# A change to a kernel

A Trainium2 kernel in raw Bass. Each change is traced through the code before it is run; then its result is given, and at the end why.

## The inputs

The reference program's inputs, by name, type and shape:

~~~text
x: float32 [8, 128, 256]
fside_S2_0: float32 [128]
ctx_2048: float32 [8, 128, 256]
mask_SxS2_bc0: bool [128, 128]
mask_BxS2_bk0: bool [8, 128]
L0_attn_Wq: float32 [256, 256]
L0_attn_Wk: float32 [256, 256]
L0_attn_Wv: float32 [256, 256]
L0_attn_Wo: float32 [256, 256]
L0_attn_bo: float32 [256]
L0_xattn_k: float32 [16, 256]
L0_ffn_shared_w1: float32 [2, 256, 176]
L0_ffn_shared_b1: float32 [2, 176]
L0_ffn_shared_w2: float32 [2, 176, 256]
L0_ffn_shared_b2: float32 [2, 256]
L0_ffn_routed_w1: float32 [16, 256, 176]
L0_ffn_routed_b1: float32 [16, 176]
L0_ffn_routed_w2: float32 [16, 176, 256]
L0_ffn_routed_b2: float32 [16, 256]
L0_ffn_centroids: float32 [16, 256]
L0_ffn_bias: float32 [16]
L1_attn_Wq: float32 [256, 256]
L1_attn_bq: float32 [256]
L1_attn_Wk: float32 [256, 256]
L1_attn_bk: float32 [256]
L1_attn_Wv: float32 [256, 256]
L1_attn_bv: float32 [256]
L1_attn_Wo: float32 [256, 256]
L1_attn_bo: float32 [256]
L1_xattn_Wq: float32 [256, 256]
L1_xattn_bq: float32 [256]
L1_xattn_Wk: float32 [64, 256]
L1_xattn_bk: float32 [64]
L1_xattn_Wv: float32 [64, 256]
L1_xattn_bv: float32 [64]
L1_xattn_Wo: float32 [256, 256]
L1_xattn_bo: float32 [256]
L1_ffn_router_w: float32 [32, 256]
L1_ffn_e_bias: float32 [32]
L1_ffn_W_gate: float32 [32, 256, 128]
L1_ffn_W_up: float32 [32, 256, 128]
L1_ffn_W_down: float32 [32, 128, 256]
L1_ffn_shared_gate: float32 [256, 256]
L1_ffn_shared_up: float32 [256, 256]
L1_ffn_shared_down: float32 [256, 256]
~~~

## The kernel

This version passes the check below. Parts that the changes do not touch are left out, as marked.

~~~python
from contextlib import ExitStack
import concourse.bass as bass
from concourse import mybir
from concourse.alu_op_type import AluOpType as ALU
ACT = mybir.ActivationFunctionType
AX = mybir.AxisListType
F32 = mybir.dt.float32
BF16 = mybir.dt.bfloat16
F16 = mybir.dt.float16
U8 = mybir.dt.uint8
U16 = mybir.dt.uint16
P = 128
B = 8
D = 256
DC = D // P
T = B * P
# ... lines 17 to 20 left out
QUARTER = 32
# ... lines 22 to 34 left out
CAP = -(-5 * T // (4 * E1))
# ... lines 36 to 43 left out
def decoder_kernel(nc, A, out):
    ctx = ExitStack()
    with ctx:
# ... lines 47 to 49 left out
        def S(name):
            if name not in sems:
                sems[name] = ctx.enter_context(nc.semaphore(name))
            return sems[name]
# ... lines 54 to 57 left out
        ctxT = sb("ctxT", [P, DC, T])
# ... lines 59 to 66 left out
        blocks = sb("blocks", [4, 2, P], F16)
        chgroup = sb("chgroup", [P, P])
        before = sb("before", [P, P], BF16)
# ... lines 70 to 94 left out
        R2 = sb("R2", [P, 16384])
# ... lines 96 to 101 left out
        QS = R2[:, 4096:8192].bitcast(F16).rearrange("p (g t) -> p g t", g=8)
        KSa = R1[:, 4096:8192].bitcast(F16).rearrange("p (g t) -> p g t", g=8)
        KSb = R2[:, 8192:12288].bitcast(F16).rearrange("p (g t) -> p g t", g=8)
# ... lines 105 to 163 left out
        VS = VP[:, :].rearrange("p (b h e) -> p b h e", b=B, h=16)
# ... lines 165 to 194 left out
        E2 = [xn[:, 0:6, :].rearrange("p (e w) d -> p e (w d)", e=2), ctxT[:, :, 0:3 * D]]
        gact = ctxT[:, 0, :].rearrange("p (n t) -> p n t", n=2)
        uact = ctxT[:, 1, :].rearrange("p (n t) -> p n t", n=2)
# ... lines 198 to 206 left out
        blocks_scr = nc.dram_tensor("blocks_scr", (2, 4, 8 * T), F16, kind="Internal").ap()
        SELF0 = dict(n="a0", pair=pair0, LM=LMs, H=16, dv=16, upb=2, wt=0, sc=0.25, qb=0, vb=None, ob=0, KS=KSa)
        SELF1 = dict(n="a1", pair=pair1, LM=LMs, H=16, dv=16, upb=2, wt=1, sc=0.25, qb=1, vb=1, ob=2, KS=KSb)
        CROSS = dict(n="ax", LM=LMs, H=32, dv=8, upb=4, wt=0, sc=float(8.0 ** -0.5), qb=2, vb=3, ob=4, KS=KSx)
        ATTENTIONS = [SELF0, SELF1, CROSS]
# ... lines 212 to 219 left out
        FIRST = [(SELF0, 0)]
        SECOND = [(SELF1, 0), (CROSS, CROSS_FROM)]
# ... lines 222 to 237 left out
        def turned_at(run, t):
            c, b = batch_at(run, t, 10)
            if run is FIRST or (c is SELF1 and b < 2):
                return c, b
            c, b = batch_at(run, t, 11)
            return (None, None) if c is SELF1 and b < 2 else (c, b)
# ... lines 244 to 251 left out
        def scores_of(part):
            b0, b1 = PARTS[part]
            first = 256 if part == 0 else b0 * E1
            return PS[:, (7, 0)[part], first:first + (b1 - b0) * E1].rearrange("p (b e) -> p b e", e=E1)
        def ranks_of(part):
            b0, b1 = PARTS[part]
            return PS[:, (5, 6)[part], 0:(b1 - b0) * E1]
        STAGE = {"a0": 0, "a1": 3, "ax": 4}
        QUERIES = {14: [(0, 0)], 15: [(0, 1)], 19: [(1, 0)], 21: [(1, 1)], 23: [(2, 0)], 25: [(2, 1)], 27: [(3, 0)], 29: [(3, 1)]}
        def query_place(q, cc):
            return PS[:, 5, 256:512]
        def unit_heads(c, u):
            if c is CROSS:
                return [(16 * k + 4 * (u % 4) + j, 64 * k + 32 * (u % 4 // 2), 24, 4 * (u % 2) + j)
                        for k in range(2) for j in range(4)]
            return [(8 * (u % 2) + 2 * j + k, 64 * k, 52, 4 * (u % 2) + j) for k in range(2) for j in range(4)]
        def first_products(c, half):
            return (1, 0) if c["n"] == "a1" and half == 0 else (0, 1)
        def key_at(c, idx):
            return idx // 4 if c is CROSS else idx
        def turn_at(run, t, lag):
            c, u = unit_at(run, t, lag)
            if c is CROSS:
                return (c, u, past(c, "t1") + u // 2) if u % 2 else (None, None, None)
            return (c, u, past(c, "t1") + u) if c else (None, None, None)
        def value_ring(c, half):
            return 4 if c["n"] == "a1" else 2
        def turned(stage, b):
            if stage in (1, 4, 5):
                return PS[:, 5, 256:512]
            return bank({0: 6, 2: 4, 3: 2}[stage] + b % 2, 256)
        PIECES = [(e, r, 128 * k, min(CAP - r, 128 * (k + 1) - CAP * e - r), k)
                  for e in range(E1) for k in range(SC) for r in [max(0, 128 * k - CAP * e)]
                  if r < CAP and 128 * (k + 1) > CAP * e]
        def dense(piece):
            e, r, first, n, k = piece
            row = CAP * e + r - first
            return (Yd[row:row + n, k, :],
                    Yp[64 * (e % 2) + r:64 * (e % 2) + r + n, e // GE % 4, e % GE // 2, :])
        def weights_of(e0, e1):
            if e0 < WRING:
                return EW[:, e0:e1, :]
            if e0 < WRING + GE:
                return EV[:, e0 - WRING:e1 - WRING, :]
            if e0 < WRING + 2 * GE:
                at, e = divmod(e0 - WRING - GE, 2)
                return E2[at][:, e:e + e1 - e0, :]
            return EW[:, e0 - WRING - 2 * GE:e1 - WRING - 2 * GE, :]
        def pieces(gr):
            return 16 * sum(p_[0] // GE == gr for p_ in PIECES)
        PLAIN = NS * FF // P
        UNITS = ([(blk, half) for half in range(NH) for blk in range(PLAIN)]
                 + [(blk, half) for blk in range(PLAIN, NB0 - TAIL) for half in range(NH)]
                 + [(blk, half) for half in range(NH) for blk in range(NB0 - TAIL, NB0)])
        N0 = len(UNITS)
        HALF_DONE = [max(i for i in range(N0) if UNITS[i][1] == half) for half in range(NH)]
        BLOCK_DONE = [max(i for i in range(N0) if UNITS[i][0] == blk) for blk in range(NB0)]
        GATED = [i for i in range(N0) if UNITS[i][0] >= PLAIN]
        def block_rows(blk):
            return P if blk < NB0 - 1 else LAST0
        def summed(half, t):
            return PS[:, 4 + 2 * half + t // 2, t % 2 * 256:t % 2 * 256 + 256]
        def gate_rows(i):
            blk = UNITS[i][0]
            first, last = blk * P, min(F0, (blk + 1) * P)
            return [(e, max(first, e * FF) - first, min(last, (e + 1) * FF) - first)
                    for e in range(NE0) if e * FF < last and (e + 1) * FF > first]
        def gates_loaded(n):
            return 16 * sum(len(gate_rows(GATED[k])) for k in range(n % 4, n + 1, 4))
        NGR = E1 // GE
        GS = GE * CAP
        def onehot(engine, b):
            return engine.tensor_tensor(Pm[:, b, :].rearrange("p (e c) -> p e c", e=E1),
                                        vl1[:, b, :].unsqueeze(2).broadcast_to([P, E1, CAP]),
                                        slot_iota[:, :].unsqueeze(1).broadcast_to([P, E1, CAP]), ALU.is_equal)
        block = ctx.enter_context(nc.Block())
        @block.sync
        def _(sp):
            def load(dst, src, sem, **kw):
                sp.dma_start(dst, src, **kw).then_inc(S(sem), 16)
# ... lines 332 to 350 stand in the diff
                dv = c["dv"]
                for half in range(NH):
                    ts = slice(half * HF, (half + 1) * HF)
                    for n, w in enumerate(first_products(c, half)):
                        to = (QS, c["KS"])[w]
                        for cc in range(DC):
                            sp.wait_ge(S("att_qk_hi"), past(c, "qk_hi") + 4 * half + 2 * n + cc + 1)
                            sp.wait_ge(S("att_qk"), past(c, "qk") + 4 * half + 2 * n + cc + 1)
                            for term, part in enumerate(((0, 0, 1), (2, 3, 2))[w]):
                                spread(to[:, :, ts], 64 * cc + dv * term, c["pair"][half][:, part, cc, :], dv,
                                       f"att_stacked{half}")
            def stack_cross(to, src, parts, rows, sem):
                for tile in range(4):
# ... lines 364 to 372 stand in the diff
            load(b2cat[:, :], A["b2"], "b_e0")
            load(m8[:, :], A["masks"], "b_ax")
            for half in range(NH):
                ts = slice(half * HF, (half + 1) * HF)
                sp.wait_ge(S("g0T"), half + 1)
                sp.dma_start(g_scr[:, ts], g0T[:, ts]).then_inc(S("g_parked"), 16)
            sp.wait_ge(S("g_parked"), 16 * NH)
            def gates(n):
                i = GATED[n]
                ts = slice(UNITS[i][1] * HF, (UNITS[i][1] + 1) * HF)
                if n >= 4:
                    sp.wait_ge(S("hg"), n - 3)
                for e, lo, hi in gate_rows(i):
                    sp.dma_start(grow[lo:hi, n % 4, :],
                                 g_scr[e:e + 1, ts].broadcast_to([hi - lo, HF])).then_inc(S(f"grow{n % 4}"), 16)
            for n in range(4):
                gates(n)
            sp.wait_ge(S("att_proj"), B)
            load(WTs[0][:, :, :, :], A["wt_ax"], "w_ax")
# ... lines 392 to 398 stand in the diff
            sp.wait_ge(S("kx_lo"), NH)
            stack_cross(KSx, lambda tile, rows: kx[rows * tile:rows * tile + rows], (0, 1, 0), 16, "kx_stacked")
            def experts(e0, e1):
                gr = e0 // GE
                sp.dma_start(weights_of(e0, e1), A["experts"][:, e0:e1, :]).then_inc(S(f"ew{gr}"), 16)
            experts(0, 4)
            experts(4, 8)
            experts(8, 10)
            for q in range(4):
                ts = slice(q * 256, (q + 1) * 256)
                sp.wait_ge(S("qx_hi"), 2 * (q + 1))
                sp.wait_ge(S("qx_lo"), 2 * (q + 1))
                sp.wait_ge(S("att_st"), past(SELF1, "st") + 2 * SELF1["upb"] * (q + 1))
                stack_cross(QS[:, :, ts], lambda tile, rows: qx[rows * (tile % 2):rows * (tile % 2) + rows, :, tile // 2, ts],
                            (0, 0, 1), 64, f"qx_stacked{q}")
            sp.wait_ge(S("att_proj"), 2 * B)
            load(WTs[1][:, :, :, :], A["wt_s1"], "w_s1")
            sp.wait_ge(S("att_st"), past(CROSS, "st") + 4 * B)
            experts(10, 12)
            experts(12, 16)
            sp.wait_ge(S("gather_ps"), 1)
            sp.wait_ge(S("w3"), 1)
            experts(16, 20)
            sp.wait_ge(S("xh_lo"), split_before(5) + B)
            experts(20, 22)
            sp.wait_ge(S("hs"), NH * DC)
            experts(22, 24)
            for gr in range(NGR):
                if gr + 6 < NGR:
                    sp.wait_ge(S("y_ps"), gr + 1)
                    experts(GE * (gr + 6), GE * (gr + 7))
                sp.wait_ge(S("yp"), gr + 1)
                for p in PIECES:
                    if p[0] // GE == gr and p[0] % 4 != 3:
                        sp.dma_start(*dense(p)).then_inc(S(f"yd{gr}"), 16)
            for b in range(B):
                sp.wait_ge(S("x_updated"), 5 * B + b + 1)
                sp.dma_start(out[:, b, :], X[:, b, :]).then_inc(S("stored"), 16)
            sp.wait_ge(S("stored"), 16 * B)
        @block.gpsimd
        def _(pool):
            chain = [0]
            def link(ins):
                chain[0] += 1
                ins.then_inc(S("pool_chain"), 1)
                pool.wait_ge(S("pool_chain"), chain[0])
            g = nc.gpsimd
            link(g.memset(mhalf[:, :], -0.5))
            def rstd_of(stage, b, n=1):
                pool.wait_ge(S("var_ready"), stage * B + b + n)
                link(g.tensor_scalar(veps[:, b:b + n], mv[:, b:b + n, 1], EPS, None, ALU.add))
                g.tensor_tensor(rstd[:, b:b + n], veps[:, b:b + n], mhalf[:, :].broadcast_to([P, n]),
                                ALU.pow).then_inc(S("rstd"), n)
            def band(t, v, lo, hi, pattern, mult=1, fill0=1.0):
                link(g.memset(v, 1.0))
                link(g.affine_select(out=v, in_=v, compare_op=ALU.is_ge, fill=0.0, base=lo,
                                     pattern=pattern, channel_multiplier=mult))
                return g.affine_select(out=v, in_=v, compare_op=ALU.is_ge, fill=0.0, base=hi,
                                       pattern=[[-s, n] for s, n in pattern], channel_multiplier=-mult)
            link(g.memset(ident[:, :], 0.0))
# ... lines 459 to 466 stand in the diff
            g.affine_select(out=blocks[:, 1, :], in_=blocks[:, 1, :], compare_op=ALU.is_ge, fill=0.0, base=-QUARTER,
                            pattern=[[1, P]], channel_multiplier=-QUARTER).then_inc(S("blocks"), 1)
            def add_row(c, stage, b):
                pool.wait_ge(S("rows"), 16)
                pool.wait_ge(S("ln_done"), stage * B + b + 1)
                g.tensor_tensor(X[:, b, :], X[:, b, :], bbc[:, c["ob"], :], ALU.add).then_inc(S("x_biased"), 1)
            def low_part(stage, b):
                pool.wait_ge(S("xh_hi"), split_before(stage) + b + 1)
                g.tensor_tensor(high_low(stage, b, 1), xn[:, b, :], high_low(stage, b, 0),
                                ALU.subtract).then_inc(S("xh_lo"), 1)
            def weights_low(sem, n, lo, w, hi):
                pool.wait_ge(S(sem + "_hi"), n)
                g.tensor_tensor(lo, w, hi, ALU.subtract).then_inc(S(sem + "_lo"), 1)
            def attention(run):
                for t in steps(run, 11):
                    if run is SECOND and t == 8:
                        weights_low("w16ax", 1, W16ax[:, 1], WTs[0][:, 0], W16ax[:, 0])
                    if run is SECOND and t - CROSS_FROM in (18, 22):
                        w = (t - CROSS_FROM) // 4 - 4
                        weights_low("w16s1", w + 1, W16s1[:, w, 1], WTs[1][:, w], W16s1[:, w, 0])
                    c, b = batch_at(run, t, 10)
                    if c and c is not SELF0:
                        low_part(STAGE[c["n"]] + 1, b)
                    c, u = unit_at(run, t, 0)
                    if c is CROSS:
                        pool.wait_ge(S("xmask"), 2)
                        n = number(c, u)
                        pool.wait_ge(S("att_st"), n - 2)
                        for k in range(2):
                            pool.wait_ge(S("att_mx"), 2 * n + k + 1)
                            g.tensor_tensor(LMs[:, n % 3, 4 * k:4 * k + 4, :],
                                            mx[:, n % 4, 4 * k:4 * k + 4].unsqueeze(2).broadcast_to([P, 4, P]),
                                            xmask[:, u // c["upb"], :].unsqueeze(1).broadcast_to([P, 4, P]),
                                            ALU.subtract).then_inc(S("att_lm"), 1)
                    c, b = batch_at(run, t, 8)
                    if c:
                        rstd_of(STAGE[c["n"]] + 1, b)
                    c, b = batch_at(run, t, 10)
                    if c is SELF1:
                        add_row(CROSS, 4, b)
            for b in range(0, B, 4):
                rstd_of(0, b, 4)
            link(g.memset(identb[:, :], 0.0))
            g.affine_select(out=identb[:, :], in_=identb[:, :], compare_op=ALU.not_equal, fill=1.0, base=0,
                            pattern=[[-1, P]], channel_multiplier=1).then_inc(S("const"), 1)
            pool.wait_ge(S("const"), 1)
            g.tensor_scalar(negidb[:, :], ident[:, :], -1.0, None, ALU.mult).then_inc(S("const"), 1)
            link(g.memset(causal_k[:, :], 0.0))
            link(g.affine_select(out=causal_k[:, :], in_=causal_k[:, :], compare_op=ALU.is_ge, fill=NEG, base=0,
                                 pattern=[[1, P]], channel_multiplier=-1))
            link(g.memset(causal[:, :], 0.0))
            g.affine_select(out=causal[:, :], in_=causal[:, :], compare_op=ALU.is_ge, fill=NEG, base=0,
                            pattern=[[-1, P]], channel_multiplier=1).then_inc(S("const"), 1)
            pool.wait_ge(S("const"), 1)
            g.tensor_copy(identh[:, :], ident[:, :]).then_inc(S("const"), 1)
            band(chgroup, chgroup[:, :].rearrange("p (a i) -> p a i", a=CH), 0, CI - 1,
                 [[-CI, CH], [0, CI]]).then_inc(S("const"), 1)
            link(g.memset(onesb[:, :], 1.0))
            g.affine_select(out=before[:, :], in_=onesb[:, :], compare_op=ALU.is_ge, fill=0.0, base=-1,
                            pattern=[[1, P]], channel_multiplier=-1).then_inc(S("const"), 1)
            g.iota(slot_iota[:, :], pattern=[[1, CAP]], base=-1000, channel_multiplier=0,
                   allow_small_or_imprecise_dtypes=True).then_inc(S("const"), 1)
            for b in range(B):
                add_row(SELF0, 0, b)
            attention(FIRST)
            pool.wait_ge(S("xnT_ready"), 2 * B)
            pool.wait_ge(S("ctxT_loaded"), 16)
            for h in range(CH):
                if h >= 2:
                    pool.wait_ge(S("conv_done"), 2 * (h - 1))
                for m in range(DC):
                    v = xnT[:, m, :].rearrange("p (b c) -> p b c", b=B)[:, :, h * CI:(h + 1) * CI]
                    k = ctxT[:, m, :].rearrange("p (b c) -> p b c", b=B)[:, :, h * CI:(h + 1) * CI]
                    g.tensor_tensor(kv[:, h % 2, m, :].rearrange("p (b j i) -> p b j i", b=B, j=CI),
                                    v.unsqueeze(2).broadcast_to([P, B, CI, CI]),
                                    k.unsqueeze(3).broadcast_to([P, B, CI, CI]),
                                    ALU.mult).then_inc(S("kv_ready"), 1)
                if h % 2 == 0:
                    b = h // 2
                    pool.wait_ge(S("ctx_loaded"), 16)
# ... lines 547 to 584 left out
            for b in range(B):
                add_row(SELF1, 3, b)
# ... lines 587 to 597 left out
            link(g.tensor_tensor(gt1, gt1, rc1.unsqueeze(2).broadcast_to([P, B, E1]), ALU.mult))
# ... lines 599 to 606 left out
        def _(act):
            s = nc.scalar
            chain = [0]
            def link(ins):
                chain[0] += 1
                ins.then_inc(S("act_chain"), 1)
                act.wait_ge(S("act_chain"), chain[0])
# ... lines 614 to 630 left out
            def prepare(c, stage):
                i = 0
                for half in range(NH):
# ... lines 634 to 642 left out
                    if c is SELF1 and half == 0:
# ... lines 644 to 655 left out
            def attention(run):
                for t in steps(run, 13):
# ... lines 658 to 666 left out
                    if c and c is not SELF0:
# ... lines 668 to 719 left out
            act.dma_start(small[:, :], A["small"]).then_inc(S("small"), 16)
            act.dma_start(bbc[:, :, :], A["rows"]).then_inc(S("rows"), 16)
            prepare(SELF0, 0)
# ... lines 723 to 795 left out
            prepare(SELF1, 3)
# ... lines 797 to 839 left out
        def _(dve):
            v = nc.vector
            chain = [0]
            def link(ins):
                chain[0] += 1
                ins.then_inc(S("dve_chain"), 1)
                dve.wait_ge(S("dve_chain"), chain[0])
# ... lines 847 to 871 left out
            def prepare(c, half_done=None):
                dv = c["dv"]
                if c is SELF0:
# ... lines 875 to 878 left out
                for half in range(NH):
# ... lines 880 to 893 left out
                    for b in range(4 * half, 4 * half + 4):
                        dve.wait_ge(S("att_v_ps"), past(c, "v_ps") + b + 1)
                        to = VS[:, b, :, 0:dv]
                        of = bank(4 + b % value_ring(c, half), D).rearrange("p (h e) -> p h e", h=16)
                        if c["vb"] is None:
                            v.tensor_copy(to, of).then_inc(S("att_v"), 1)
                        else:
                            v.tensor_tensor(to, of, bbc[:, c["vb"], :].rearrange("p (h e) -> p h e", h=16),
                                            ALU.add).then_inc(S("att_v"), 1)
            def cross_keys():
# ... lines 904 to 909 left out
                v.tensor_tensor(VX[:, :, :], bank(3).rearrange("p (b e) -> p b e", b=B),
                                bbc[:, 3, 0:64].unsqueeze(1).broadcast_to([P, B, 64]), ALU.add).then_inc(S("vx"), 1)
            def cross_values(part):
# ... lines 913 to 919 left out
                elif part == 2:
                    dve.wait_ge(S("b_ax"), 16)
                    v.tensor_tensor(xmask[:, :, :], mk8[:, :, :],
                                    mq8[:, :].unsqueeze(1).broadcast_to([P, B, P]), ALU.max).then_inc(S("xmask"), 1)
# ... lines 924 to 931 left out
            def attention(run):
                for t in steps(run, 10):
                    c, u, n = turn_at(run, t, 6)
                    if c:
# ... lines 936 to 940 left out
                        if c is CROSS:
                            r = rec[:, n % 2, :]
                            o = bank(7, 2 * P).rearrange("p (x e) -> p x e", x=16)
                            to = att[:, nb % 2, u % 4 // 2 * P:(u % 4 // 2 + 1) * P].rearrange("p (x d) -> p x d", x=16)
                            link(v.reciprocal(r, o[:, :, dv]))
                            v.tensor_tensor(to, o[:, :, 0:dv], r.unsqueeze(2).broadcast_to([P, 16, dv]),
                                            ALU.mult).then_inc(S("att_att"), 1)
                        else:
                            r = rec[:, n % 2, 0:8].rearrange("p (j k) -> p j k", j=4)
                            o = bank(7, 2 * P).rearrange("p (k j e) -> p j k e", j=4, k=2)
                            to = att[:, nb % 2, u % 2 * P:(u % 2 + 1) * P].rearrange("p (j k d) -> p j k d", j=4, k=2)
                            link(v.reciprocal(r, o[:, :, :, dv]))
                            v.tensor_tensor(to, o[:, :, :, 0:dv], r.unsqueeze(3).broadcast_to([P, 4, 2, dv]),
# ... lines 954 to 996 left out
            def pair_scores(part):
# ... lines 998 to 1000 left out
                link(v.tensor_tensor(sb1[:, bs, :], rs1[:, bs, :],
                                     ebias[:, :].unsqueeze(1).broadcast_to([P, b1 - b0, E1]), ALU.add))
# ... lines 1003 to 1023 left out
            def expert_best(part):
# ... lines 1025 to 1027 left out
                link(v.tensor_tensor(mk1[:, bs, 0:E1].rearrange("p b (g k) -> p b g k", g=NG1),
                                     sb1[:, bs].rearrange("p b (g k) -> p b g k", g=NG1),
                                     gmask1[:, bs].unsqueeze(3).broadcast_to([P, b1 - b0, NG1, E1 // NG1]), ALU.mult))
# ... lines 1031 to 1050 left out
            prepare(SELF0)
# ... lines 1052 to 1057 left out
            for h in range(CH):
                for m in range(DC):
                    i = DC * h + m
                    dve.wait_ge(S("conv_done"), i + 1)
                    x1 = ctxT[:, m, :].rearrange("p (b c) -> p b c", b=B)[:, :, h * CI:(h + 1) * CI]
                    z = zb[:, i % 4, :].rearrange("p (b j i) -> p b j i", b=B, j=CI)
                    v.tensor_tensor(z, bank(i % 4).rearrange("p (b j i) -> p b j i", b=B, j=CI),
                                    x1.unsqueeze(2).broadcast_to([P, B, CI, CI]), ALU.mult).then_inc(S("z"), 1)
# ... lines 1066 to 1084 left out
            link(v.tensor_tensor(sc0[:, :, 0:NR], rs0, bias0[:, :].unsqueeze(1).broadcast_to([P, B, NR]), ALU.add))
# ... lines 1086 to 1099 left out
            v.tensor_tensor(gf0[:, :, NS:NE0], gv0, gr0.unsqueeze(2).broadcast_to([P, B, NR]),
# ... lines 1101 to 1141 left out
            prepare(SELF1, half_done)
# ... lines 1143 to 1167 left out
            for hb in range(2):
                dve.wait_ge(S("wslot_ps"), hb + 1)
                for k in range(5):
                    ins = v.tensor_tensor(wprod[:, k, :, :],
                                          PS[:, 6 + hb, k * 96:(k + 1) * 96].rearrange("p (s e) -> p s e", s=3),
                                          slot_of[:, 5 * hb + k, :].unsqueeze(1).broadcast_to([P, 3, E1]), ALU.mult)
# ... lines 1174 to 1198 left out
        def _(pe):
# ... lines 1200 to 1232 left out
            def prepare(c, stage):
                WT = WTs[c["wt"]]
                def queries_or_keys(half, w):
                        pe.wait_ge(S("xnT_ready"), stage * B + 4 * half + 4)
                        for cc in range(DC):
# ... lines 1238 to 1240 left out
                            if c is SELF0:
# ... lines 1242 to 1248 left out
                def values(half):
                    for b in range(4 * half, 4 * half + 4):
# ... lines 1251 to 1253 left out
                        if c is SELF0:
# ... lines 1255 to 1264 left out
            def cross_keys():
                pe.wait_ge(S("x_updated"), 2 * B)
                for half in range(NH):
                    for dc in range(DC):
                        ins = mm(bank(6 + half, parts=64), wkv[:, 0, dc, :], ctxT[:, dc, half * HF:(half + 1) * HF], dc == 0, dc == 1)
                    ins.then_inc(S("kx_ps"), 1)
            def cross_values(b):
                for dc in range(DC):
                    ins = mm(PS[:, 3, b * 64:(b + 1) * 64], ctxT[:, dc, b * P:(b + 1) * P], wkv[:, 1, dc, :], dc == 0, dc == 1)
# ... lines 1274 to 1281 left out
            def attention(run):
                def operands_ready(c, u):
# ... lines 1284 to 1295 left out
                    if c is not CROSS and u == 0:
                        pe.wait_ge(S("blocked"), 64 * (1 + ATTENTIONS.index(c)))
                def mask(c, u):
                    n = number(c, u)
                    for k in range(2):
                        pe.wait_ge(S("att_mx"), 2 * n + k - 1)
                        mm(bank(k), identb[:, :], xmask[:, u // c["upb"], :].unsqueeze(1).broadcast_to([P, 4, P]), True, False)
                def on_diagonal(i, row, corner):
                    rows = slice(row, row + QUARTER)
                    for first in range(0, P, QUARTER):
                        cols = slice(first, first + QUARTER)
                        ins = mm(PS[cols, i, :].rearrange("p (j w) -> p j w", j=4)[:, :, cols], identb[rows, rows],
                                 corner[rows, rows].unsqueeze(1).broadcast_to([QUARTER, 4, QUARTER]), False, True)
                    return ins
                def later_keys(c, u):
                    for k in range(2):
                        ins = on_diagonal(k, QUARTER * k, causal)
                    ins.then_inc(S("att_s"), 1)
                def later_keys_by_key(c, u):
                    n = number(c, u)
                    for k in range(2):
                        ins = on_diagonal(2 + (2 * n + k) % 3, QUARTER * (2 + k), causal_k)
                    ins.then_inc(S("att_st"), 1)
                def scores(c, u):
                    n = number(c, u)
                    ts = slice(u // c["upb"] * P, (u // c["upb"] + 1) * P)
                    for j in range(4):
                        for k in range(2):
                            if c is not CROSS and j == 0 and n >= 1:
                                pe.wait_ge(S("att_mx"), 2 * n + k - 1)
                            _, row, rows, idx = unit_heads(c, u)[4 * k + j]
                            ins = mm(PS[:, k, j * P:(j + 1) * P], QS[row:row + rows, idx, ts],
                                     c["KS"][row:row + rows, key_at(c, idx), ts], c is not CROSS and j == 0,
# ... lines 1329 to 1331 left out
                def less_max(c, u):
                    n = number(c, u)
                    for k in range(2):
# ... lines 1335 to 1341 left out
                        for j in range(4):
                            most = (LMs[:, n % 3, 4 * k + j, :] if c is CROSS
                                    else mx[:, n % 4, 4 * k + j:4 * k + j + 1].broadcast_to([P, P]))
                            mm(PS[:, 2 + i % 3, j * P:(j + 1) * P], most, negidb[:, :], j == 0, False)
                def scores_by_key(c, u):
                    n = number(c, u)
                    ts = slice(u // c["upb"] * P, (u // c["upb"] + 1) * P)
                    if c is CROSS:
                        for k in range(2):
                            _, row, rows, idx = unit_heads(c, u)[4 * k]
                            ins = mm(bank(2 + (2 * n + k) % 3), KSx[row:row + rows, key_at(c, idx), ts],
                                     QS[row:row + rows, idx:idx + 4, ts], False, True)
                        ins.then_inc(S("att_st"), 1)
                        return
                    for j in range(4):
                        for k in range(2):
                            _, row, rows, idx = unit_heads(c, u)[4 * k + j]
                            mm(PS[:, 2 + (2 * n + k) % 3, j * P:(j + 1) * P], c["KS"][row:row + rows, idx, ts],
                               QS[row:row + rows, idx, ts], False, False)
# ... lines 1361 to 1383 left out
                for t in steps(run, 12):
                    older, of = unit_at(run, t, 2)
                    if older:
                        less_max(older, of)
                    c, u = unit_at(run, t, 0)
                    if older and older is not CROSS:
                        scores_by_key(older, of)
# ... lines 1391 to 1397 left out
                    if older is CROSS:
                        scores_by_key(older, of)
                    elif older:
                        later_keys_by_key(older, of)
# ... lines 1402 to 1485 left out
            turn, queries_or_keys, values = prepare(SELF0, 0)
            for half in range(NH):
                turn(half)
                pe.wait_ge(S("w_a0"), 16)
                for w in first_products(SELF0, half):
# ... lines 1491 to 1494 left out
            pe.wait_ge(S("ctxT_loaded"), 16)
# ... lines 1496 to 1578 left out
            turn, queries_or_keys, values = prepare(SELF1, 3)
# ... lines 1580 to 1594 left out
            pe.wait_ge(S("att_qk"), past(SELF1, "qk") + 2)
            turn(1)
            for w in first_products(SELF1, 1):
# ... lines 1598 to 1706 left out
def lay_out(a):
# ... lines 1708 to 1759 left out
    masks = np.concatenate([np.broadcast_to(mk.reshape(1, B * P), (P, B * P)), mq], axis=1)
    return dict(
        x=a["x"].transpose(1, 0, 2), ctx=a["ctx_2048"].transpose(1, 0, 2),
        ctxT=a["ctx_2048"].reshape(T, DC, P).transpose(2, 1, 0),
# ... lines 1764 to 1788 left out
~~~

## The check

Each version is built for the chip and then run in the instruction-level simulator with its race detector on. The run must end, and the outputs must be finite and agree with the reference within bounds. A version can fail by a data race, a semaphore race, a deadlock, NaN or inf, wrong values, a read of memory that it has not written, or a refusal by the build. The simulator fills memory that was never written with NaN and refuses most reads of bytes that still belong to an earlier tile.

## Change 1, to the kernel above

~~~diff
--- before.py
+++ after.py
@@ -332,19 +332,11 @@
             for b in range(B):
                 load(X[:, b, :], A["x"][:, b, :], f"x_loaded{b}")
             load(WTs[0][:, :, :, :], A["wt_a0"], "w_a0")
-            def later_blocks(c):
-                for which, to in ((0, QS), (1, c["KS"])):
-                    for row in (48, 112):
-                        sp.dma_start(to[row:row + 4, :, :].rearrange("p g t -> p (g t)"),
-                                     blocks_scr[which]).then_inc(S("blocked"), 16)
             sp.wait_ge(S("blocks"), 1)
-            for which in range(2):
-                sp.dma_start(blocks_scr[which].rearrange("p (a t) -> p a t", t=P),
-                             blocks[:, which:which + 1, :].broadcast_to([4, 8 * B, P])).then_inc(S("blocks_parked"), 16)
-            sp.wait_ge(S("blocks_parked"), 32)
-            later_blocks(SELF0)
-            sp.wait_ge(S("w_a0"), 16)
-            load(ctxT[:, :, :], A["ctxT"], "ctxT_loaded")
+            for which, to in ((0, QS), (1, KSa)):
+                for row in (48, 112):
+                    sp.dma_start(to[row:row + 4, :, :].rearrange("p g (b t) -> p (g b) t", b=B),
+                                 blocks[:, which:which + 1, :].broadcast_to([4, 8 * B, P])).then_inc(S("blocked"), 16)
             def spread(to, row, src, dv, sem):
                 sp.dma_start(to[row:row + dv], src).then_inc(S(sem), 16)
             def stack(c):
@@ -364,9 +356,13 @@
                     for term, part in enumerate(parts):
                         spread(to, 32 * tile + 8 * term, src(tile, rows)[:, part, :], 8, sem)
             stack(SELF0)
+            load(ctxT[:, :, :], A["ctxT"], "ctxT_loaded")
             load(Toe[:, :, :], A["toe"], "toe_loaded")
             load(CT[:, :, :], A["ctx"], "ctx_loaded")
             load(WTs[1][:, :, :, :], A["wt_a1"], "w_a1")
+            for which in range(2):
+                sp.dma_start(blocks_scr[which].rearrange("p (n t) -> p n t", t=P),
+                             blocks[:, which:which + 1, :].broadcast_to([4, 8 * B, P])).then_inc(S("blocks_parked"), 16)
             sp.wait_ge(S("att_st"), 2 * B)
             load(W1[:, :, :], A["w1"], "w_e0")
             load(W2[:, :, :], A["w2"], "w_e0")
@@ -392,7 +388,11 @@
             for n in range(4, len(GATED)):
                 gates(n)
             sp.wait_ge(S("down0"), N0)
-            later_blocks(SELF1)
+            sp.wait_ge(S("blocks_parked"), 32)
+            for which, to in ((0, QS), (1, KSb)):
+                for row in (48, 112):
+                    sp.dma_start(to[row:row + 4, :, :].rearrange("p g t -> p (g t)"),
+                                 blocks_scr[which]).then_inc(S("blocked"), 16)
             stack(SELF1)
             sp.wait_ge(S("w16_hi"), 2 * NB0)
             sp.wait_ge(S("w16_lo"), 2 * NB0)
@@ -459,8 +459,6 @@
             g.affine_select(out=ident[:, :], in_=ident[:, :], compare_op=ALU.not_equal, fill=1.0, base=0,
                             pattern=[[-1, P]], channel_multiplier=1).then_inc(S("const"), 1)
             link(g.memset(blocks[:, 0, :], HUGE))
-            link(g.affine_select(out=blocks[:, 0, :], in_=blocks[:, 0, :], compare_op=ALU.is_ge, fill=0.0, base=0,
-                                 pattern=[[1, P]], channel_multiplier=-QUARTER))
             link(g.affine_select(out=blocks[:, 0, :], in_=blocks[:, 0, :], compare_op=ALU.is_ge, fill=0.0,
                                  base=QUARTER - 1, pattern=[[-1, P]], channel_multiplier=QUARTER))
             link(g.memset(blocks[:, 1, :], -HUGE))
~~~

### Trace

1. The diff, hunk by hunk.
 - SP start: `later_blocks` goes. The `blocks_scr` writes, the `blocks_parked` wait, the `w_a0` wait and the early `ctxT` load leave this place. Four DMAs now go from `blocks` (SBUF) straight into QS and KSa rows 48..51 and 112..115, semaphore `blocked`.
 - After `stack(SELF0)`: the `ctxT` load, and after the `w_a1` load the two DMAs into `blocks_scr`, semaphore `blocks_parked`.
 - Before `stack(SELF1)`: the wait on `blocks_parked` at 32, then four DMAs from `blocks_scr` into QS and KSb, semaphore `blocked`.
 - Pool: one `affine_select` on `blocks[:, 0, :]`, with its `link`, is removed.

2. Shapes of the direct DMAs. QS is 4096 fp32 columns bitcast to F16, so 8192 elements as g=8, t=1024. `to[row:row+4, :, :]` is [4, 8, 1024]. `"p g (b t) -> p (g b) t"` with b=8 gives t=128 and (g b)=64, with steps g=1024, b=128, which merge into one step of 128. The source `blocks[:, which:which+1, :]` is [4, 1, 128], broadcast to [4, 64, 128]. The shapes agree. The partition is dim 0 on both sides and steps one row, and later dims stay in the row, so the SBUF addressing rule in the Trainium skill's page on DMA is kept. That page also lets a source repeat, while a destination must name each element once; here it does. F16 to F16 is no cast, so the SP queue is legal. There are 4*64 = 256 runs of 256 B over k=4 engines, 64 each plus the semaphore descriptor, far below 65,535.

3. Are the bytes the same as before? Formerly `blocks_scr[which]` held, per row, 64 copies of the 128 columns, and was copied flat. Element (g, 128b+t) was blocks[p, which, t]. The direct form gives the same.

4. Does any other early access meet these rows? `stack(SELF0)` writes `64 * cc + dv * term` for dv=16: rows 0, 16, 32 and 64, 80, 96, each 16 long, so 0..47 and 64..111. Rows 48..51 and 112..115 stay apart. The former writes had only the `blocks` and `blocks_parked` waits before them, neither of which ordered any user of R1 or R2. What else uses R1 and R2 this early stands in left-out lines; the only order dropped is the scratch round trip, which names no other engine.

5. Who writes `blocks` before the read? Pool's final instruction on plane 1 carries `.then_inc(S("blocks"), 1)`, and every earlier one on plane 0 and plane 1 is in `link`, which waits on completion. SP's `wait_ge(S("blocks"), 1)` precedes the four DMAs. Later reads for the scratch writes are behind the same wait in program order. No printed line writes `blocks` afterwards.

6. The count of `blocked`. SELF0: 2 targets * 2 rows * 16 = 64. PE waits 64 * (1+0) = 64. SELF1: another 64, total 128, and PE waits 64 * 2 = 128. Could SELF1 increments help the wait for 64? They are issued after `sp.wait_ge(S("down0"), N0)` and `att_proj`, `att_st` waits, all reached by PE after its first attention started, hence after its wait for 64. Each threshold is the full sum of the increments issued so far, so no partial completion can satisfy it.

7. The scratch. Two DMAs give `blocks_parked` 32 at full completion; SP waits 32 before the four reads. Issue order alone would not order a write and a read in DRAM, but this wait covers both writes. The read `blocks_scr[which]` is [4, 8192], and the destination `p (g t)` is [4, 8192]. The writes use `"p (n t) -> p n t"` with t=128, which is n=64: only a renamed letter. KSb is named directly where `c["KS"]` of SELF1 was KSb. The position before `stack(SELF1)` is the old one, so reuse of QS keeps its old ordering.

8. Does the later `ctxT` load close a cycle? It now sits behind `stack(SELF0)`, which waits on `att_qk_hi` and `att_qk` for both halves. Those come from the SELF0 preparation. PE's printed order is `turn(half)`, `wait_ge(S("w_a0"), 16)`, the products over both halves, and only then `pe.wait_ge(S("ctxT_loaded"), 16)`. Pool waits for `ctxT_loaded` after `attention(FIRST)` and after having issued `rstd_of(0, b, 4)`, `add_row` and the constants. DVE calls `prepare(SELF0)` ahead of its convolution loop, and ACT `prepare(SELF0, 0)`. Some lines of ACT and DVE before these calls are left out, so an early `ctxT` wait there cannot be excluded by reading; no printed one exists. Nothing printed in the SELF0 preparation reads the context.

9. Does some reader of WTs[0] or ctxT lose its guard through the removed `w_a0` wait? That wait was SP's own, and PE waits on `w_a0` itself. WTs[0] is rewritten only after `att_proj` reaches B. For ctxT: Pool's products wait on `ctxT_loaded`; DVE's x1 comes after `conv_done`, downstream of Pool's `kv_ready`; PE has its own wait. The load has no earlier tenant to clear in the printed code, and the experts' reuse through `E2` comes far later.

10. The removed select. Old plane 0: memset HUGE, keep where t - 32p >= 0, keep where 31 - t + 32p >= 0. Row p was HUGE only on block p. New plane 0: HUGE wherever t <= 32p + 31, so row 0 on t 0..31, row 1 on 0..63, row 3 on all 128. Plane 1: -HUGE where t - 32 - 32p >= 0; row 0 on 32..127, row 3 nowhere. Plane 0 goes to QS and plane 1 to KS. Is the mask still causal?

11. For query block a and key block c, the four rows add the sum over p with p >= a and p < c of -HUGE*HUGE.
 - a=0, c=0: no p, 0. a=2, c=1: p >= 2 and p < 1, none, 0. a=3, c=3: none, 0.
 - a=0, c=1: p=0, one term. a=1, c=3: p=1, 2, two terms. a=0, c=3: three terms.
 So permitted pairs get exact zeros, and forbidden pairs get one to three times the old value. The select was redundant. Can the triple overflow? HUGE's value is left out, but an F16 is at most 65504, so three squares are about 1.3e10, finite in fp32 PSUM. The exponential of a still lower value is 0 as before, and the row maximum comes from permitted keys. Diagonal blocks rely on `causal` and `causal_k`, untouched.

12. Pool neighbours of the removed instruction. The memset is linked, and the next select reads its output after that wait. `chain[0]` counts dynamically, so one fewer link shifts both increments and waits together.

13. Does CROSS see these rows? Its stacks write 32*tile + 8*term, three terms, rows 32..55 and 96..119 among them, and so overwrite 48..51 and 112..115 in QS as before; KSx was never a target.

14. Weighing. The mask algebra stays exact on permitted pairs, the counts of `blocked` and `blocks_parked` meet their waits, and no printed wait closes a cycle. The riskiest new access is the direct broadcast DMA from `blocks`, closed by `sp.wait_ge(S("blocks"), 1)` on its source and by `pe.wait_ge(S("blocked"), 64 * ...)` on its result. The remaining doubt lies in left-out early users of R1, R2 and `ctxT_loaded`. A pass is expected.

Verdict before the run: it passes the check (chance of passing: 88 in 100).

### Result

The version passed the check. It also gave the right result on a Trainium2 chip.

## Why change 1 passed

A near version failed with a data race:

~~~text
RaceCondition: Single-core race (core 0)
WRITE(R2) without proper synchronization with prior op READ(R2) that updates blocks_parked to 16, but this WRITE only waited on blocks_parked >= 0. The prior op is SDMA packets on HWDGE queue of SP (qSPDynamicHW) engines 0,1,2,3 (#41 on engine 0).
Prior Instruction I-111 :  SP DMACopy wait:S[blocked]>=64 out=[dt.float16@blocks_scr_set:[[8192, 4], [1, 8192]]] in=[dt.float16@R2_set+1581056:[[32768, 4], [1, 8192]]] queue=qSPDynamicHW mode=Copy oob_is_err=True cce_op=AluOpType.bypass single_packet=False ant_dge_precooked=True  update:S[blocks_parked]+=16
[cut]
~~~

From that version to this one:

~~~diff
--- before.py
+++ after.py
@@ -361,9 +361,8 @@
             load(CT[:, :, :], A["ctx"], "ctx_loaded")
             load(WTs[1][:, :, :, :], A["wt_a1"], "w_a1")
-            sp.wait_ge(S("blocked"), 64)
-            for which, of in ((0, QS), (1, KSa)):
-                sp.dma_start(blocks_scr[which], of[48:52, :, :].rearrange("p g t -> p (g t)")).then_inc(S("blocks_parked"), 16)
+            for which in range(2):
+                sp.dma_start(blocks_scr[which].rearrange("p (n t) -> p n t", t=P),
+                             blocks[:, which:which + 1, :].broadcast_to([4, 8 * B, P])).then_inc(S("blocks_parked"), 16)
             sp.wait_ge(S("att_st"), 2 * B)
-            sp.wait_ge(S("blocks_parked"), 32)
             load(W1[:, :, :], A["w1"], "w_e0")
             load(W2[:, :, :], A["w2"], "w_e0")
@@ -390,4 +389,5 @@
                 gates(n)
             sp.wait_ge(S("down0"), N0)
+            sp.wait_ge(S("blocks_parked"), 32)
             for which, to in ((0, QS), (1, KSb)):
                 for row in (48, 112):
~~~

The easiest place to break is the parking of the masks in `blocks_scr`. It is issued without any wait right behind the `w_a1` load, and SP first waits for it after `down0`; its source must stay unchanged until the DMA has read it. `blocks[:, which:which + 1, :]` keeps it right: Pool's last write of `blocks` precedes `sp.wait_ge(S("blocks"), 1)`, and no printed line writes `blocks` again.

The near version read the masks from `of[48:52, :, :]` in QS and KSa. Its message names I-111 reading `R2_set+1581056`. That is 48 rows of 32768 F16 elements plus 8192, the column where QS begins. It then names a WRITE(R2) that waited only on `blocks_parked >= 0`. SP's own wait for 32 came after `att_st`, which does not order another engine's write of R2. The writer is not named; likely it is another engine's reuse of R2 or QS. The rule comes from the message: another engine's write needs a wait that covers the earlier DMA's read.

The moved `sp.wait_ge(S("blocks_parked"), 32)` still covers both scratch writes before `blocks_scr` is read, as the Trainium skill's DMA page requires of a dependent DMA. The removed `affine_select` was redundant, because plane 1 has p < c and the extra HUGE entries meet only later keys.

The trace in hindsight. The forecast was right. Step 5 decided it: `blocks` is complete at the wait, and "No printed line writes `blocks` afterwards" covers the late scratch writes too. Step 7 closed the scratch itself with 32 = 2 * 16. Recounted: 64 and 128 for `blocked`, 64 * 128 = 8192 elements per row, and mask terms of none, one, two and three all hold. Step 4 rested on left-out users of R1 and R2, step 8 on left-out ACT and DVE lines, and step 11 on the unseen HUGE. The pass settles these for the simulator, and the right result on the chip agrees. The closing step named the direct broadcast as riskiest, while the near run points at the source of the scratch write.

To carry over. When a DMA's completion wait is moved later or its source is changed, list every engine's later writes to that source and check that each is ordered after the DMA's read, as by a wait on the DMA's semaphore or on later work of an engine that waited for it, or that nothing rewrites the source. Check separately that the destination's reader waits for the full count.
